# A change to a kernel

A Trainium2 kernel in Tile for eight cores. Each change is traced through the code before it is run; then its result is given, and at the end why.

## The inputs

From the reference program:

~~~python
kernel_name = 'mk_macaron_d2_jaxref_r8_5182d2'
~~~

The reference program's inputs, by name, type and shape, before any split over the cores:

~~~text
L0_attn_hidden_states: bfloat16 [2, 1024, 256]
L0_attn_Wq: bfloat16 [256, 256]
L0_attn_Wk: bfloat16 [256, 256]
L0_attn_Wv: bfloat16 [256, 256]
L0_attn_Wo: bfloat16 [256, 256]
L0_ffn_proj1: bfloat16 [1024, 256]
L0_ffn_proj1_bias: bfloat16 [1024]
L0_ffn_proj2: bfloat16 [256, 1024]
L0_ffn_proj2_bias: bfloat16 [256]
L0_ffn_gate_w: bfloat16 [256, 8]
L1_attn_Wq: bfloat16 [2048, 256]
L1_attn_Wk: bfloat16 [512, 256]
L1_attn_Wv: bfloat16 [512, 256]
L1_attn_Wo: bfloat16 [256, 2048]
L1_attn_bo: bfloat16 [256]
L1_ffn_W1: bfloat16 [6, 1024, 256]
L1_ffn_B1: bfloat16 [6, 1024]
L1_ffn_W2: bfloat16 [6, 256, 1024]
L1_ffn_B2: bfloat16 [6, 256]
L1_ffn_LN_G: bfloat16 [5, 256]
L1_ffn_LN_B: bfloat16 [5, 256]
~~~

## The kernel

This version passes the check below.

~~~python
import numpy as np
import ml_dtypes
from contextlib import ExitStack
from concourse import mybir, bass
from concourse.masks import make_identity
dt = mybir.dt
AF = mybir.ActivationFunctionType
ALU = mybir.AluOpType
AX = mybir.AxisListType
BF = dt.bfloat16
F32 = dt.float32
EPS = 1e-5
BETA = 0.5
LO, HI = 1e-20, 1e20
def input_shard_spec():
    return {}
def _tables():
    t = np.arange(8)[:, None] + 8 * np.arange(128)[None, :]
    p = np.arange(128)
    inv = 1.0 / (10000.0 ** (np.arange(0, 16, 2, dtype=np.float64) / 16.0))
    ang = t[:, None, :] * inv[p % 8][None, :, None]
    sgn = np.where(p % 16 < 8, -1.0, 1.0)[None, :, None]
    cs = np.concatenate([np.cos(ang), np.sin(ang) * sgn], axis=2).astype(np.float32)
    R, r = p // 16, p % 16
    q = np.arange(16)
    c = np.arange(8)
    m = (8 * r + R)[None, :, None] <= (8 * q[None, None, :] + c[:, None, None])
    neg = np.zeros((8, 128, 128), np.float32)
    for g in range(4):
        neg[:, 32 * g:32 * g + 16, :] = np.where(m, 0.0, -1e30).transpose(0, 2, 1)
    eye = np.tile((p[:, None] % 32 == q[None, :]).astype(np.float32), (8, 1, 4))
    hm = np.concatenate([p[:, None] // 16 == c[None, :], (p[:, None] // 16) % 2 == np.arange(2)[None, :]],
                        axis=1).astype(np.float32)
    key = (128 * np.arange(8)[:, None, None] + 8 * np.arange(16)[None, None, :]
           + np.arange(8)[None, :, None]).reshape(-1)
    full = (key[None, None, :] <= t[:, :, None]).astype(ml_dtypes.bfloat16)
    f32 = np.concatenate([cs, np.tile(hm, (8, 1, 1))], axis=2)
    eye1 = np.tile(np.repeat((p[:, None] == q[None, :]).astype(np.float32), 4, axis=1), (8, 1, 1))
    b16 = np.concatenate([neg, eye, eye1], axis=2).astype(ml_dtypes.bfloat16)
    tab = np.concatenate([f32, np.ascontiguousarray(b16).view(np.float32)], axis=2)
    return np.ascontiguousarray(tab), full
def kernel(tc, ins, outs):
    nc = tc.nc
    out = outs[0]
    V, S, G, T = nc.vector, nc.scalar, nc.gpsimd, nc.tensor
    tab_np, full_np = _tables()
    tab_d = nc.inline_tensor(tab_np, name="tables")
    full_d = nc.inline_tensor(full_np, name="full_mask")
    GRP = [list(range(8))]
    with tc.sbuf_pool(name="const", bufs=1) as cp, \
            tc.sbuf_pool(name="work", bufs=2) as wp, \
            tc.psum_pool(name="psum", bufs=1) as pp, \
            tc.manual_schedule(engines={mybir.EngineType.Pool, mybir.EngineType.PE, mybir.EngineType.SP,
                                        mybir.EngineType.Activation, mybir.EngineType.DVE}):
        ab = {"es": ExitStack()}
        def banks(nm):
            ab["es"].close()
            ab["es"] = ExitStack()
            ab["pool"] = ab["es"].enter_context(tc.psum_pool(name=nm, bufs=1))
        def A(shape):
            return ab["pool"].tile(shape, F32, name="A", tag="A", bufs=4)
        def A2():
            return ab["pool"].tile([128, 2, 512], F32, name="AA", tag="AA", bufs=2)
        banks("psA0")
        def Y(shape, dtype=F32):
            return pp.tile(shape, dtype, name="Y", tag="Y", bufs=2)
        def TP(shape, dtype=BF):
            return pp.tile(shape, dtype, name="T", tag="T", bufs=2)
        def W(shape, dtype, tag, bufs=2):
            return wp.tile(shape, dtype, name=tag, tag=tag, bufs=bufs)
        es0 = ExitStack()
        ap0 = es0.enter_context(tc.sbuf_pool(name="a0", bufs=1))
        pida = nc.scalar.partition_id()
        def wT(src, kt, cols, nm, pool=cp, eng=None):
            t_ = pool.tile([128, kt, cols], BF, name=nm)
            (eng or nc.sync).dma_start_transpose(out=t_[:], in_=src[:, :])
            return t_
        xb = ap0.tile([128, 2, 256], BF, name="xb")
        Xv = ins["L0_attn_hidden_states"].rearrange("b (p j) d -> j p b d", j=8)
        nc.scalar.dma_start(out=xb[:], in_=Xv[bass.ds(pida, 1)].rearrange("j p b d -> (j p) b d"))
        wz = ap0.tile([128, 512], BF, name="wz")
        V.memset(wz[:], 0.0)
        p1r = cp.tile([128, 1024], BF, name="p1r")
        V.memset(p1r[:], 0.0)
        nc.scalar.dma_start(out=p1r[0:1, :], in_=ins["L0_ffn_proj1_bias"].rearrange("(a p) -> a p", a=1))
        b2p = cp.tile([128, 256], BF, name="b2p")
        nc.scalar.dma_start(out=b2p[:], in_=ins["L0_ffn_proj2_bias"][:].partition_broadcast(128))
        tab = cp.tile([128, 394], F32, name="tab")
        nc.scalar.dma_start(out=tab[:], in_=tab_d[bass.ds(pida, 1)].rearrange("j p f -> (j p) f"))
        cs = tab[:, 0:256].rearrange("p (a f) -> p a f", a=2)
        hm = tab[:, 256:266]
        mneg = tab[:, 266:330].bitcast(BF)
        eye = tab[:, 330:362].bitcast(BF).rearrange("p (h q) -> p h q", q=16)
        eye1 = tab[:, 362:394].bitcast(BF)
        def table(func):
            S.preload_act_table(func)
        table(AF.Gelu)
        p1T = wT(ins["L0_ffn_proj1"], 2, 1024, "p1T")
        p2T = wT(ins["L0_ffn_proj2"], 8, 256, "p2T")
        vecg = ap0.tile([20, 128], BF, name="vecg")
        nc.sync.dma_start(out=vecg[0:10], in_=ins["L1_ffn_LN_G"].rearrange("n (a p) -> (n a) p", p=128))
        nc.sync.dma_start(out=vecg[10:20], in_=ins["L1_ffn_LN_B"].rearrange("n (a p) -> (n a) p", p=128))
        b1r = ap0.tile([128, 1024], BF, name="b1r")
        V.memset(b1r[:], 0.0)
        nc.sync.dma_start(out=b1r[0:6, :], in_=ins["L1_ffn_B1"][:, :])
        wkT = wT(ins["L0_attn_Wk"], 2, 256, "wkT", ap0)
        wvT = wT(ins["L0_attn_Wv"], 2, 256, "wvT", ap0)
        wqT = wT(ins["L0_attn_Wq"], 2, 256, "wqT", ap0)
        W1T = [wT(ins["L1_ffn_W1"][i], 2, 1024, f"W1T{i}") for i in range(2)]
        idn = cp.tile([128, 128], BF, name="idn")
        make_identity(nc, idn[:])
        nhalf = cp.tile([128, 1], F32, name="nhalf")
        G.memset(nhalf[:], -0.5)
        ones = cp.tile([128, 1], F32, name="ones")
        G.memset(ones[:], 1.0)
        stl = [cp.tile([128, 9], F32, name=f"st{k}") for k in range(4)]
        for k in range(4):
            V.memset(stl[k][:, 6:8], 0.0)
            V.memset(stl[k][:, 8:9], 256.0 * EPS)
        def warm(n, lhsT=None):
            for _ in range(n):
                T.matmul(out=A([128, 512])[:], lhsT=wz[:, 0:128] if lhsT is None else lhsT, rhs=wz[:],
                         start=True, stop=True)
        warm(13)
        onr = cp.tile([128, 128], BF, name="onr")
        V.memset(onr[:], 1.0)
        cnt = [0]
        x0 = [xb[:, 0, :], xb[:, 1, :]]
        xt = [[cp.tile([128, 256], F32, name=f"x{k}_{b}")[:] for b in range(2)] for k in range(3)]
        nh1 = [cp.tile([128, 256], BF, name=f"nh1_{b}") for b in range(2)]
        nb1 = [cp.tile([128, 256], BF, name=f"nb1_{b}") for b in range(2)]
        nbs = cp.tile([128, 256], BF, name="nbs")
        h1t = cp.tile([128, 8, 128], BF, name="h1t")
        def ln_stat(src):
            st = stl[cnt[0] % 4]
            cnt[0] += 1
            mv = W([128, 2], F32, "mv", 4)
            rs = W([128, 1], F32, "rs", 4)
            V.bn_stats(out=st[:, 0:6], in_=src)
            V.bn_aggr(out=mv[:], in_=st[:])
            G.tensor_tensor(out=rs[:], in0=mv[:, 1:2], in1=nhalf[:], op=ALU.pow)
            if GAP:
                GAP.pop(0)()
            return mv, rs
        def ln_norm(src, mv, rs, nh=None):
            if nh is None:
                nh = W([128, 256], BF, "nh", 4)
            V.tensor_scalar(out=nh[:], in0=src, scalar1=mv[:, 0:1], scalar2=rs[:],
                            op0=ALU.subtract, op1=ALU.mult)
            return nh
        def ln_hat(src, nh=None):
            return ln_norm(src, *ln_stat(src), nh)
        def to_T(nh, dst):
            evac(trans(nh), dst, None)
        def evac(tp, dst=None, off=BETA):
            if dst is None:
                dst = W([128, 2, 128], BF, "nT")[:]
            if off is None:
                V.tensor_copy(out=dst, in_=tp[:])
            else:
                V.tensor_scalar(out=dst, in0=tp[:], scalar1=off, scalar2=None, op0=ALU.add)
            return dst
        def trans(nh):
            tp = TP([128, 2, 128])
            for k in range(2):
                T.transpose(out=tp[:, k, :], in_=nh[:, k * 128:(k + 1) * 128], identity=idn[:])
            return tp
        def mm1(nT, w1, brow=None, hT=None, hook=None):
            if hT is None:
                hT = W([128, 8, 128], BF, "hT", 3)
            for half in range(2):
                ps = A([128, 4, 128])
                for j in range(4):
                    hc = half * 4 + j
                    hs = slice(hc * 128, (hc + 1) * 128)
                    for k in range(2):
                        T.matmul(out=ps[:, j, :], lhsT=w1[:, k, hs], rhs=nT[:, k, :],
                                 start=k == 0, stop=k == 1 and brow is None)
                    if brow is not None:
                        T.matmul(out=ps[:, j, :], lhsT=brow[:, hs], rhs=onr[:], start=False, stop=True)
                if half == 0 and hook is not None:
                    hook()
                for j in range(0, 4, 2):
                    S.activation(out=hT[:, 4 * half + j:4 * half + j + 2, :], in_=ps[:, j:j + 2, :], func=AF.Gelu)
            return hT
        def mm2a(hT, w2, nb):
            y = Y([128, 256])
            T.matmul(out=y[:], lhsT=idn[:], rhs=nb, start=True, stop=False)
            for hc in range(5):
                T.matmul(out=y[:], lhsT=hT[:, hc, :], rhs=w2[:, hc, :], start=False, stop=False)
            return y
        def mm2b(y, hT, w2):
            for hc in range(5, 8):
                T.matmul(out=y[:], lhsT=hT[:, hc, :], rhs=w2[:, hc, :], start=False, stop=hc == 7)
        st_ = [{}, {}]
        GAP = []
        def ready(t):
            d = st_[t]
            d["nT"] = evac(trans(d["nh"]), None, d["off"])
            if d.get("nbl") is not None:
                d.pop("nbl")()
        def half_step(t, w1, w2, post, other=None):
            d = st_[t]
            hT = mm1(d["nT"], w1, p1r if w1 is p1T else None)
            y = mm2a(hT, w2, d["nb"])
            if other is not None:
                other()
            mm2b(y, hT, w2)
            post(t, y)
        def post_mid(i, nh_out=None, nb_out=None):
            def f(t, y):
                d = st_[t]
                nh = ln_hat(y[:], None if nh_out is None else nh_out[t])
                nb = W([128, 256], BF, "nb", 4) if nb_out is None else nb_out[t]
                V.tensor_tensor(out=nb[:], in0=nh[:], in1=G_b[:, i, :], op=ALU.mult)
                d.update(nh=nh, nb=nb[:], off=BETA)
                add = lambda: V.tensor_tensor(out=nb[:], in0=nb[:], in1=LB1[:, i, :], op=ALU.add)
                if nb_out is None:
                    d["nbl"] = add
                else:
                    add()
            return f
        def start1(t, src, nh_out=None, nb_out=None):
            d = st_[t]
            nh = ln_hat(src, nh_out)
            nb = W([128, 256], BF, "nb", 4) if nb_out is None else nb_out
            V.tensor_tensor(out=nb[:], in0=nh[:], in1=B2_0[:], op=ALU.add)
            d.update(nh=nh, nb=nb[:], off=BETA)
        def resid(dst, src):
            def f(t, y):
                V.scalar_tensor_tensor(out=dst[t], in0=y[:], scalar=0.5, in1=src[t], op0=ALU.mult, op1=ALU.add)
            return f
        def then(f, g):
            def h(t, y):
                f(t, y)
                g(t)
            return h
        def start0(t, src):
            d = st_[t]
            d.update(nh=ln_hat(src), nb=b2p[:], off=None)
        def flag_sum(sums, n):
            ok = W([128, n], F32, "ok", 1)
            V.tensor_scalar(out=ok[:], in0=sums, scalar1=LO, scalar2=None, op0=ALU.is_gt)
            V.scalar_tensor_tensor(out=ok[:], in0=sums, scalar=HI, in1=ok[:], op0=ALU.is_lt, op1=ALU.mult)
            okr = W([128, 1], F32, "okr", 1)
            V.tensor_reduce(out=okr[:], in_=ok[:], axis=AX.X, op=ALU.add)
            return okr
        def flag_reduce(okr):
            f = TP([1, 1], F32)
            T.matmul(out=f[:], lhsT=okr[:], rhs=ones[:], start=True, stop=True)
            fi = W([1, 1], dt.int32, "fi", 1)
            V.tensor_copy(out=fi[:], in_=f[:])
            return fi
        def load_flag(fi, n):
            _, (v,) = nc.values_load_multi_w_load_instructions(
                fi[:], min_val=0, max_val=n * 128, skip_runtime_bounds_check_because="a count of n*128 flags")
            return v
        def safe_head(fp, scale, nd):
            sm, p, pt, qf, kf, vf = (fp[k] for k in ("sm", "p", "pt", "qf", "kf", "vf"))
            for half in range(2):
                ps = A([128, 512])
                sl = slice(half * 512, half * 512 + 512)
                T.matmul(out=ps[:], lhsT=qf, rhs=kf[:, sl], start=True, stop=True)
                V.tensor_tensor(out=sm[:, sl], in0=ps[:], in1=m01[:, sl], op=ALU.mult)
            V.tensor_tensor(out=sm, in0=sm, in1=fp["mneg"], op=ALU.add)
            mx = W([128, 1], F32, "mx", 1)
            V.tensor_reduce(out=mx[:], in_=sm, axis=AX.X, op=ALU.max)
            V.tensor_scalar(out=sm, in0=sm, scalar1=mx[:], scalar2=None, op0=ALU.subtract)
            S.activation(out=p, in_=sm, func=AF.Exp, scale=scale)
            for half in range(2):
                tp = TP([128, 4, 128])
                for j in range(4):
                    T.transpose(out=tp[:, j, :], in_=p[:, (half * 4 + j) * 128:(half * 4 + j + 1) * 128],
                                identity=idn[:])
                V.tensor_copy(out=pt[:, half * 4:half * 4 + 4, :], in_=tp[:])
            c = Y([128, nd + 1])
            for kb in range(8):
                T.matmul(out=c[:], lhsT=pt[:, kb, :], rhs=vf[:, kb, :], start=kb == 0, stop=kb == 7)
            rc = W([128, 1], F32, "rcf", 1)
            V.reciprocal(out=rc[:], in_=c[:, nd:nd + 1])
            return c, rc
        def scratch(t0, t1, t2, t3, nd):
            fp = {"sm": t0.bitcast(F32), "kf": t1[:, 0:1024], "mneg": t1[:, 1024:2048],
                  "p": t2[:, 0:1024], "pt": t2[:, 1024:2048].rearrange("p (k f) -> p k f", f=128),
                  "qf": t3[:, 0:128], "cf": t3[:, 128:256],
                  "vf": t3[:, 256:256 + 8 * (nd + 1)].rearrange("p (k f) -> p k f", k=8)}
            V.tensor_scalar(out=fp["mneg"], in0=m01[:], scalar1=1.0, scalar2=3e38,
                            op0=ALU.subtract, op1=ALU.mult)
            return fp
        ap = ap0
        KG = ap.tile([128, 2, 8, 2, 128], BF, name="KG")
        VG = ap.tile([128, 2, 8, 272], BF, name="VG")
        P0 = [ap.tile([128, 16, 128], BF, name=f"P0_{k}") for k in range(8)]
        va = [ap.tile([128, 16, 17], BF, name=f"va{b}") for b in range(2)]
        kT = [ap.tile([128, 2, 128], BF, name=f"kT{b}") for b in range(2)]
        nTa = [ap.tile([128, 2, 128], BF, name=f"nTa{b}") for b in range(2)]
        qe = ap.tile([128, 2, 2, 2, 128], BF, name="qe")
        KB = ap.tile([128, 2, 2, 8, 8, 16], BF, name="KB")
        sums0 = ap.tile([128, 2, 16], F32, name="sums0")
        ctx0 = ap.tile([128, 2, 256], BF, name="ctx0")
        wkR = ap.tile([128, 2, 256], BF, name="wkR")
        wqR = ap.tile([128, 2, 256], BF, name="wqR")
        for b in range(2):
            G.memset(va[b][:, :, 16:17], 1.0)
        for kb in range(1, 6):
            G.memset(P0[kb][:, :, 0:16 * kb], 0.0)
        xa = xt[0]
        def rot(dst, src, f=G.tensor_copy):
            d4 = dst[:].rearrange("p k (h t e) -> p (k h) t e", t=2, e=8)
            s4 = src[:].rearrange("p k (h t e) -> p (k h) t e", t=2, e=8)
            for tw in range(2):
                f(out=d4[:, :, tw, :], in_=s4[:, :, 1 - tw, :])
        gT = cp.tile([128, 2, 6], F32, name="gT")
        lT = cp.tile([128, 2, 6], F32, name="lT")
        Lm = ap0.tile([128, 12, 128], BF, name="Lm")
        sel = ap0.tile([128, 6, 128], BF, name="sel")
        def prep_vec():
            gps = TP([128, 20])
            T.transpose(out=gps[:], in_=vecg[:], identity=idn[:20, :20])
            V.memset(gT[:, :, 0:1], 1.0)
            V.memset(lT[:, :, 0:1], -1.0 / 256.0)
            for k in range(2):
                V.tensor_copy(out=gT[:, k, 1:6], in_=gps[:, k:10:2])
                V.scalar_tensor_tensor(out=lT[:, k, 1:6], in0=gps[:, 10 + k:20:2], scalar=1.0 / BETA,
                                       in1=gT[:, k, 1:6], op0=ALU.mult, op1=ALU.subtract)
            V.tensor_scalar(out=lT[:, :, 1:6], in0=lT[:, :, 1:6], scalar1=1.0 / 256.0, scalar2=None, op0=ALU.mult)
            V.tensor_copy(out=Lm[:], in_=lT[:].rearrange("p k n -> p (k n)").unsqueeze(2).to_broadcast([128, 12, 128]))
            V.tensor_scalar(out=sel[:], in0=idn[:, 0:6].unsqueeze(2).to_broadcast([128, 6, 128]),
                            scalar1=1.0 / (256.0 * BETA), scalar2=None, op0=ALU.mult)
        AS = [ap0.tile([128, 2, 512], BF, name=f"AS{i}") for i in range(2)]
        def prep_pe(i, half, alloc):
            sl = slice(half * 512, half * 512 + 512)
            aps = alloc()
            for k in range(2):
                T.matmul(out=aps[:], lhsT=Lm[:, 6 * k + i, :], rhs=W1T[i][:, k, sl], start=k == 0, stop=False)
                yield None
            T.matmul(out=aps[:], lhsT=sel[:, i, :], rhs=b1r[:, sl], start=False, stop=True)
            yield aps
        def prep_dv(i, half, src, ks=(0, 1)):
            sl = slice(half * 512, half * 512 + 512)
            for k in ks:
                V.scalar_tensor_tensor(out=W1T[i][:, k, sl], in0=W1T[i][:, k, sl], scalar=gT[:, k, i:i + 1],
                                       in1=src, op0=ALU.mult, op1=ALU.add)
        def prep_act(i, half, dst):
            for aps in prep_pe(i, half, lambda: A([128, 512])):
                pass
            S.copy(out=dst, in_=aps[:])
        def prep_all():
            for i in range(2, 5):
                for half in range(2):
                    for aps in prep_pe(i, half, lambda: TP([128, 512], F32)):
                        if aps is not None:
                            prep_dv(i, half, aps[:])
                        yield
        PIECES = prep_all()
        def pieces(n):
            for _ in range(n):
                next(PIECES, None)
        cosb = cs[:, 0, :].unsqueeze(1).to_broadcast([128, 2, 128])
        sinb = cs[:, 1, :].unsqueeze(1).to_broadcast([128, 2, 128])
        def rope_mm(w, wr, nT, ps):
            for i, ww in enumerate((w, wr)):
                for d in range(2):
                    for k in range(2):
                        T.matmul(out=ps[:, i * 2 + d, :], lhsT=ww[:, k, d * 128:(d + 1) * 128],
                                 rhs=nT[:, k, :], start=k == 0, stop=k == 1)
        def rope_dve(ps, dst):
            t1 = W([128, 2, 128], F32, "rt1")
            t2 = W([128, 2, 128], F32, "rt2")
            V.tensor_tensor(out=t1[:], in0=ps[:, 0:2, :], in1=cosb, op=ALU.mult)
            V.tensor_tensor(out=t2[:], in0=ps[:, 2:4, :], in1=sinb, op=ALU.mult)
            V.tensor_tensor(out=dst, in0=t1[:], in1=t2[:], op=ALU.add)
        fin = then(resid(xa, x0), lambda t: st_[t].update(nh=ln_hat(xa[t])))
        start0(0, x0[0])
        ready(0)
        warm(2)
        start0(1, x0[1])
        h0 = mm1(st_[0]["nT"], p1T, p1r)
        prep_vec()
        rot(wkR, wkT)
        y0 = mm2a(h0, p2T, b2p[:])
        ready(1)
        mm2b(y0, h0, p2T)
        fin(0, y0)
        h1 = mm1(st_[1]["nT"], p1T, p1r)
        rot(wqR, wqT, S.copy)
        table(AF.Exp)
        to_T(st_[0]["nh"], nTa[0][:])
        y1 = mm2a(h1, p2T, b2p[:])
        mm2b(y1, h1, p2T)
        V.scalar_tensor_tensor(out=xa[1], in0=y1[:], scalar=0.5, in1=x0[1], op0=ALU.mult, op1=ALU.add)
        lnx = ln_stat(xa[1])
        with tc.collective(replica_groups=GRP, shared_outs=[KG[:], VG[:]], sems=4) as cc:
            incs = []
            def send0(b):
                incs.append(cc.remote_dma_broadcast_einops(
                    KG[:, b], kT[b][:], remote_sem=cc.sems[2 * b], repeat="R p b f -> S p R b f"))
                n = 0
                for a in range(8):
                    n += cc.remote_dma_broadcast_einops(
                        VG[:, b, a, :], va[b][16 * a:16 * a + 16].rearrange("p h e -> p (h e)"),
                        remote_sem=cc.sems[2 * b + 1], repeat="R r f -> S (R r) f")
                incs.append(n)
            def kv0(b):
                ps = A([128, 4, 128])
                rope_mm(wkT, wkR, nTa[b], ps)
                pv = A([128, 256])[:]
                for k in range(2):
                    T.matmul(out=pv, lhsT=nTa[b][:, k, :], rhs=wvT[:, k, :], start=k == 0, stop=k == 1)
                S.copy(out=va[b][:, :, 0:16], in_=pv.rearrange("p (h e) -> p h e", e=16))
                rope_dve(ps, kT[b][:])
            def q0m(b):
                ps = A([128, 4, 128])
                rope_mm(wqT, wqR, nTa[b], ps)
                return ps
            def q0v(b, ps):
                q_ = W([128, 2, 128], BF, "q")
                rope_dve(ps, q_[:])
                for v_ in range(2):
                    V.tensor_scalar(out=qe[:, b, :, v_, :], in0=q_[:], scalar1=hm[:, 8 + v_:9 + v_], scalar2=None,
                                    op0=ALU.mult)
            kv0(0)
            send0(0)
            qp = q0m(0)
            prep_act(0, 0, AS[0][:, 0, :])
            to_T(ln_norm(xa[1], *lnx), nTa[1][:])
            q0v(0, qp)
            kv0(1)
            send0(1)
            prep_act(0, 1, AS[0][:, 1, :])
            qp1 = q0m(1)
            for half in range(2):
                prep_act(1, half, AS[1][:, half, :])
            warm(2)
            for kb in range(6, 8):
                G.memset(P0[kb][:, :, 0:16 * kb], 0.0)
            for b in range(2):
                cc.wait_inc(cc.sems[2 * b], incs[2 * b], acquire=[KG[:, b]])
                cc.wait_inc(cc.sems[2 * b + 1], incs[2 * b + 1], acquire=[VG[:, b]])
        m01 = cp.tile([128, 1024], BF, name="m01")
        pids = nc.sync.partition_id()
        W2T = []
        for i in range(2, 6):
            W1T.append(wT(ins["L1_ffn_W1"][i], 2, 1024, f"W1T{i}"))
        woT = wT(ins["L0_attn_Wo"], 2, 256, "woT", ap0)
        B2_b = ap0.tile([128, 6, 256], BF, name="B2_b")
        nc.sync.dma_start(out=B2_b[:], in_=ins["L1_ffn_B2"][:, :].partition_broadcast(128))
        G_b = cp.tile([128, 5, 256], BF, name="G_b")
        nc.sync.dma_start(out=G_b[:], in_=ins["L1_ffn_LN_G"][:, :].partition_broadcast(128))
        LB1 = cp.tile([128, 5, 256], BF, name="LB1")
        nc.sync.dma_start(out=LB1[:], in_=ins["L1_ffn_LN_B"][:, :].partition_broadcast(128))
        for i in range(6):
            W2T.append(wT(ins["L1_ffn_W2"][i], 8, 256, f"W2T{i}"))
        wk1 = wT(ins["L1_attn_Wk"], 2, 512, "wk1")
        wv1 = wT(ins["L1_attn_Wv"], 2, 512, "wv1")
        wq1 = wT(ins["L1_attn_Wq"], 2, 2048, "wq1")
        wo1 = wT(ins["L1_attn_Wo"], 16, 256, "wo1")
        nc.sync.dma_start(out=m01[:], in_=full_d[bass.ds(pids, 1)].rearrange("j p f -> (j p) f"))
        bo_b = cp.tile([128, 256], BF, name="bo_b")
        nc.sync.dma_start(out=bo_b[:], in_=ins["L1_attn_bo"][:].partition_broadcast(128))
        B2_0 = cp.tile([128, 256], BF, name="B2_0")
        xc, xd = xt[1], xt[2]
        def wo0(b, cT=None):
            if cT is None:
                cT = evac(trans(ctx0[:, b]), None, None)
            y = Y([128, 256])
            for k in range(2):
                T.matmul(out=y[:], lhsT=cT[:, k, :], rhs=woT[:, k, :], start=k == 0, stop=k == 1)
            V.tensor_tensor(out=xc[b], in0=y[:], in1=xa[b], op=ALU.add)
        SEQ = [(b, kbs) for b in range(2) for kbs in ((0,), (1,), (2,), (3,), (4, 5), (6, 7))]
        NS = len(SEQ)
        AT = {}
        def kb_copy(b):
            for d in range(2):
                V.tensor_copy(out=KB[:, b, d].rearrange("p k R r -> p R k r"),
                              in_=KG[:, b, :, d, :].rearrange("p R (k r) -> p R k r", r=16))
        def qk(s_, i):
            b, kbs = SEQ[s_]
            pa = AT[s_, i] = A2()
            off = 0
            for kb in kbs:
                n = 128 - 16 * kb
                for d in range(2):
                    for gi in range(2):
                        rows = slice(64 * i + 32 * gi, 64 * i + 32 * gi + 32)
                        T.matmul(out=pa[:, gi, off + 2 * d * n:off + 2 * d * n + 2 * n],
                                 lhsT=KB[rows, b, d, kb].rearrange("p R r -> p (R r)"),
                                 rhs=qe[rows, b, d, :, 16 * kb:128], start=d == 0 and off == 0, stop=False,
                                 skip_group_check=True)
                for gi in range(2):
                    rows = slice(64 * i + 32 * gi, 64 * i + 32 * gi + 32)
                    o_ = pa[:, gi, off:off + 4 * n].rearrange("p (h q) -> p h q", q=n)[:, :, 0:16]
                    T.matmul(out=o_, lhsT=mneg[rows, :], rhs=eye[rows], start=False, stop=True,
                             skip_group_check=True)
                off += 4 * n
            off = 0
            for kb in kbs:
                n = 128 - 16 * kb
                S.activation(out=P0[kb][:, 8 * i:8 * i + 8, 16 * kb:128].rearrange("p (g h) q -> p g h q", g=2),
                             in_=pa[:, :, off:off + 4 * n].rearrange("p g (h q) -> p g h q", q=n),
                             func=AF.Exp, scale=0.25)
                off += 4 * n
        def pv(s_, i):
            b, kbs = SEQ[s_]
            if kbs[0] == 0 and i == 0:
                AT[b] = Y([128, 512])
            C = AT[b]
            for kb in kbs:
                for hp in range(8 * i, 8 * i + 8):
                    h = hp % 4 // 2 * 8 + hp // 4 * 2 + hp % 2
                    T.matmul(out=C[:, 17 * h:17 * h + 17], lhsT=P0[kb][:, hp, :],
                             rhs=VG[:, b, kb, 17 * h:17 * h + 17],
                             start=(kb == 0 and hp == 0), stop=(kb == 7 and hp == 15), skip_group_check=True)
        def ctx_out(b):
            Cv = AT[b][:, 0:272].rearrange("p (h e) -> p h e", e=17)
            rc = sums0[:, b, :]
            V.reciprocal(out=rc, in_=Cv[:, :, 16])
            V.tensor_tensor(out=ctx0[:, b].rearrange("p (h e) -> p h e", e=16), in0=Cv[:, :, 0:16],
                            in1=rc.unsqueeze(2).to_broadcast([128, 16, 16]), op=ALU.mult)
        fin0 = then(resid(xd, xc), lambda t: start1(t, xd[t], nh1[t], nb1[t]))
        def front0(hook, mid, post):
            h0 = mm1(st_[0]["nT"], p1T, p1r, None, hook)
            mid()
            y0 = mm2a(h0, p2T, b2p[:])
            post()
            mm2b(y0, h0, p2T)
            fin0(0, y0)
            mm1(st_[1]["nT"], p1T, p1r, h1t)
        def tail0a():
            AT["c"] = evac(trans(ctx0[:, 0]), None, None)
        def tail0b():
            wo0(0, AT["c"])
            AT["ln"] = ln_stat(xc[0])
        def tail0c():
            st_[0].update(nh=ln_norm(xc[0], *AT["ln"]), nb=b2p[:], off=None)
        EXTRA = {(1, 1): lambda: kb_copy(1), (5, 1): lambda: ctx_out(0), (6, 0): tail0a, (6, 1): tail0b,
                 (7, 1): tail0c, (8, 1): lambda: ready(0)}
        NPC = (0, 0, 0, 0, 1, 1, 2, 2, 2, 1, 1, 0)
        kb_copy(0)
        q0v(1, qp1)
        banks("psB")
        qk(0, 0)
        qk(0, 1)
        for i in range(2):
            for half in range(2):
                prep_dv(i, half, AS[i][:, half, :])
        for s_ in range(NS):
            for i in range(2):
                if s_ + 1 < NS:
                    qk(s_ + 1, i)
                pv(s_, i)
                if (s_, i) in EXTRA:
                    EXTRA[s_, i]()
                pieces(NPC[s_])
        G.tensor_copy(out=B2_0[:], in_=B2_b[:, 0, :])
        G.tensor_tensor(out=LB1[:], in0=LB1[:], in1=B2_b[:, 1:6, :], op=ALU.add)
        banks("psA1")
        table(AF.Gelu)
        ctx_out(1)
        def tail1a():
            AT["c"] = evac(trans(ctx0[:, 1]), None, None)
        def tail1b():
            wo0(1, AT["c"])
            ln = ln_stat(xc[1])
            AT["ok"] = flag_sum(sums0[:].rearrange("p b h -> p (b h)"), 32)
            st_[1].update(nh=ln_norm(xc[1], *ln), nb=b2p[:], off=None)
        A5 = cp.tile([128, 2, 512], BF, name="A5")
        def tail1c():
            for half in range(2):
                prep_act(5, half, A5[:, half, :])
            ready(1)
            AT["fi"] = flag_reduce(AT["ok"])
        front0(tail1a, tail1b, tail1c)
        fi = AT["fi"]
        v = load_flag(fi, 32)
        with tc.If(v != 32 * 128, preferred_fallthrough_block=False):
            fp = scratch(*[P0[k][:].rearrange("p h q -> p (h q)") for k in range(4)], 16)
            with tc.For_i(0, 2) as lb:
                with tc.For_i(0, 2) as ld:
                    V.tensor_copy(out=fp["kf"], in_=KB[:, bass.ds(lb, 1), bass.ds(ld, 1)]
                                  .rearrange("p b d k R r -> p (b d k R r)"))
                    with tc.For_i(0, 8) as lh:
                        qv = [qe[:, bass.ds(lb, 1), bass.ds(ld, 1), v_, :].rearrange("p b d q -> p (b d q)")
                              for v_ in range(2)]
                        V.tensor_tensor(out=fp["qf"], in0=qv[0], in1=qv[1], op=ALU.add)
                        V.tensor_tensor(out=fp["qf"], in0=fp["qf"],
                                        in1=hm[:, bass.ds(lh, 1)].to_broadcast([128, 128]), op=ALU.mult)
                        V.tensor_copy(out=fp["vf"], in_=VG[:, bass.ds(lb, 1), :, bass.ds((ld * 8 + lh) * 17, 17)]
                                      .rearrange("p b k e -> p (b k) e"))
                        c, rcf = safe_head(fp, 0.25, 16)
                        V.tensor_scalar(out=ctx0[:, bass.ds(lb, 1), bass.ds((ld * 8 + lh) * 16, 16)]
                                        .rearrange("p b e -> p (b e)"), in0=c[:, 0:16],
                                        scalar1=rcf[:], scalar2=None, op0=ALU.mult)
            for b in range(2):
                wo0(b)
            start0(0, xc[0])
            ready(0)
            front0(None, lambda: start0(1, xc[1]), lambda: ready(1))
        es0.close()
        xe, xf = xt[0], xt[1]
        ap = cp
        es1 = ExitStack()
        ap = es1.enter_context(tc.sbuf_pool(name="a1", bufs=1))
        KG = ap.tile([128, 2, 8, 4, 128], BF, name="K1G")
        VG = ap.tile([128, 2, 8, 516], BF, name="V1G")
        RO, RS = [], []
        o = 0
        for kb in range(8):
            RO.append(o)
            RS.append(4 * (128 - 32 * (kb // 2)))
            o += RS[-1]
        NP = 3
        P1 = [ap.tile([128, o], BF, name=f"P1_{k}") for k in range(NP)]
        va = [ap.tile([128, 4, 129], BF, name=f"va1_{b}") for b in range(2)]
        nT2 = ap.tile([128, 2, 2, 128], BF, name="nT2")
        kT = [ap.tile([128, 4, 128], BF, name=f"k1T{b}") for b in range(2)]
        Q1 = ap.tile([128, 4, 2, 128, 4], BF, name="Q1")
        KB = ap.tile([128, 2, 4, 8, 8, 16], BF, name="KB1")
        sums1 = ap.tile([128, 8, 4], F32, name="sums1")
        cT1 = ap.tile([128, 4, 2, 128, 4], BF, name="cT1")
        def kv1(b):
            ps = A([128, 4, 128])
            for j in range(4):
                for k in range(2):
                    T.matmul(out=ps[:, j, :], lhsT=wk1[:, k, j * 128:(j + 1) * 128], rhs=nT2[:, k, b, :],
                             start=k == 0, stop=k == 1)
            V.tensor_copy(out=kT[b][:], in_=ps[:])
            pv = A([128, 4, 128])
            for k in range(2):
                T.matmul(out=pv[:], lhsT=nT2[:, k, b, :], rhs=wv1[:, k, :], start=k == 0, stop=k == 1)
            S.copy(out=va[b][:, :, 0:128], in_=pv[:])
        def q1(b, kv, eng):
            ps = A([128, 4, 128])
            for g in range(4):
                h = kv * 4 + g
                for k in range(2):
                    T.matmul(out=ps[:, g, :], lhsT=wq1[:, k, h * 128:(h + 1) * 128], rhs=nT2[:, k, b, :],
                             start=k == 0, stop=k == 1)
            eng(out=Q1[:, kv, b].rearrange("p q g -> p g q"), in_=ps[:])
        y1 = mm2a(h1t, p2T, b2p[:])
        ready(0)
        mm2b(y1, h1t, p2T)
        fin0(1, y1)
        with tc.collective(replica_groups=GRP, shared_outs=[KG[:], VG[:]], sems=4) as cc:
            incs = []
            def send1(b):
                incs.append(cc.remote_dma_broadcast_einops(
                    KG[:, b], kT[b][:], remote_sem=cc.sems[2 * b], repeat="R p b f -> S p R b f"))
                n = 0
                for a in range(8):
                    n += cc.remote_dma_broadcast_einops(
                        VG[:, b, a, :], va[b][16 * a:16 * a + 16].rearrange("p h e -> p (h e)"),
                        remote_sem=cc.sems[2 * b + 1], repeat="R r f -> S (R r) f")
                incs.append(n)
            for b in range(2):
                G.memset(va[b][:, :, 128:129], 1.0)
            for k in range(NP):
                for kb in range(1, 8, 2):
                    G.memset(P1[k][:, RO[kb]:RO[kb] + 64], 0.0)
            fin = then(resid(xe, xd), lambda t: st_[t].update(nh=ln_hat(xe[t])))
            for i in range(6):
                if i == 0:
                    GAP.extend(lambda h=h, k=k: prep_dv(5, h, A5[:, h, :], (k,)) for h in range(2) for k in range(2))
                pf = post_mid(i) if i < 5 else fin
                half_step(0, W1T[i], W2T[i], pf, lambda: ready(1))
                half_step(1, W1T[i], W2T[i], pf,
                          (lambda: ready(0)) if i < 5 else (lambda: to_T(st_[0]["nh"], nT2[:, :, 0, :])))
            table(AF.Exp)
            kv1(0)
            send1(0)
            q1(0, 0, S.copy)
            q1(0, 1, S.copy)
            to_T(st_[1]["nh"], nT2[:, :, 1, :])
            kv1(1)
            send1(1)
            q1(0, 2, S.copy)
            q1(0, 3, V.tensor_copy)
            q1(1, 0, S.copy)
            q1(1, 1, S.copy)
            for b in range(2):
                cc.wait_inc(cc.sems[2 * b], incs[2 * b], acquire=[KG[:, b]])
                cc.wait_inc(cc.sems[2 * b + 1], incs[2 * b + 1], acquire=[VG[:, b]])
        def wo1a(b, lo, hi, y=None):
            if y is None:
                y = Y([128, 256])
            for h in range(lo, hi):
                T.matmul(out=y[:], lhsT=cT1[:, h // 4, b, :, h % 4], rhs=wo1[:, h, :],
                         start=h == 0, stop=h == 15)
            return y
        def wo1f(b):
            xp = W([128, 256], F32, "xp")
            V.tensor_tensor(out=xp[:], in0=xe[b], in1=bo_b[:], op=ALU.add)
            y = wo1a(b, 0, 16)
            V.tensor_tensor(out=xf[b], in0=y[:], in1=xp[:], op=ALU.add)
        def kb1(u):
            b, kv = divmod(u, 4)
            V.tensor_copy(out=KB[:, b, kv].rearrange("p k R r -> p R k r"),
                          in_=KG[:, b, :, kv, :].rearrange("p R (k r) -> p R k r", r=16))
        def qk1(u, kb):
            b, kv = divmod(u, 4)
            n = 4 * (128 - 16 * kb)
            ps = A([128, 512])[:, 0:n]
            T.matmul(out=ps, lhsT=KB[:, b, kv, kb].rearrange("p R r -> p (R r)"),
                     rhs=Q1[:, kv, b, 16 * kb:128, :], start=True, stop=False, skip_group_check=True)
            T.matmul(out=ps[:, 0:64], lhsT=mneg, rhs=eye1, start=False, stop=True, skip_group_check=True)
            o = RO[kb] + 64 * (kb % 2)
            S.activation(out=P1[u % NP][:, o:o + n], in_=ps, func=AF.Exp)
        CT = {}
        def pv1(u, m, lo, hi):
            b, kv = divmod(u, 4)
            if m % 2 == 0 and lo == 0:
                CT[m // 2] = Y([128, 2, 129])
            C = CT[m // 2]
            for kb in range(lo, hi):
                o = RO[kb] + (m - kb // 2) * 128
                T.matmul(out=C[:, m % 2, :], lhsT=P1[u % NP][:, o:o + 128], rhs=VG[:, b, kb, 129 * kv:129 * kv + 129],
                         start=kb == 0, stop=kb == 2 * m + 1)
        def ev1(u, mm):
            if mm == 0:
                CT["x"] = W([128, 4, 128], BF, "ctx1")
            C = CT[mm]
            rc = sums1[:, u, 2 * mm:2 * mm + 2]
            V.reciprocal(out=rc, in_=C[:, :, 128])
            V.tensor_tensor(out=CT["x"][:, 2 * mm:2 * mm + 2, :], in0=C[:, :, 0:128],
                            in1=rc.unsqueeze(2).to_broadcast([128, 2, 128]), op=ALU.mult)
        def tr1(u, mm):
            b, kv = divmod(u, 4)
            if mm == 0:
                CT["t"] = TP([128, 4, 128])
            tp = CT["t"]
            for m in range(2 * mm, 2 * mm + 2):
                T.transpose(out=tp[:, m, :], in_=CT["x"][:, m, :], identity=idn[:])
            if mm == 1:
                V.tensor_copy(out=cT1[:, kv, b].rearrange("p q g -> p (q g)"),
                              in_=tp[:].rearrange("p m f -> p (m f)"))
        PV = {0: ((0, 0, 2),), 1: ((1, 0, 4),), 2: ((2, 0, 3),), 3: ((2, 3, 6),), 4: ((3, 0, 3),), 5: ((3, 3, 6),),
              6: ((3, 6, 8),), 7: ()}
        def step1(u, kb):
            if 0 <= u < 8:
                for a in PV[kb]:
                    pv1(u, *a)
                if kb == 1:
                    ev1(u, 0)
                if kb == 6:
                    ev1(u, 1)
                if kb == 5:
                    tr1(u, 0)
            if kb == 0 and 0 <= u - 1 < 8:
                tr1(u - 1, 1)
        kb1(0)
        for u in range(8):
            for kb in range(8):
                qk1(u, kb)
                step1(u - 1, kb)
                if kb == 2 and u + 1 < 8:
                    kb1(u + 1)
                if u == 0 and kb in (1, 3):
                    q1(1, 2 + kb // 2, V.tensor_copy)
                if u == 5 and kb == 3:
                    wo1f(0)
                if u == 6 and kb == 2:
                    start1(0, xf[0])
                if u == 7 and kb == 3:
                    ready(0)
        table(AF.Gelu)
        for kb in range(8):
            step1(7, kb)
        xp1 = W([128, 256], F32, "xp")
        V.tensor_tensor(out=xp1[:], in0=xe[1], in1=bo_b[:], op=ALU.add)
        yw = wo1a(1, 0, 12)
        step1(8, 0)
        h0 = mm1(st_[0]["nT"], W1T[0], None, None, lambda: wo1a(1, 12, 16, yw))
        def front1(mid, h0, post):
            mid()
            y0 = mm2a(h0, W2T[0], st_[0]["nb"])
            post()
            mm2b(y0, h0, W2T[0])
            post_mid(0, nh1, nb1)(0, y0)
            mm1(st_[1]["nT"], W1T[0], None, h1t)
        def mid1():
            V.tensor_tensor(out=xf[1], in0=yw[:], in1=xp1[:], op=ALU.add)
            ln = ln_stat(xf[1])
            AT["ok"] = flag_sum(sums1[:].rearrange("p b h -> p (b h)"), 32)
            nh = ln_norm(xf[1], *ln)
            V.tensor_tensor(out=nbs[:], in0=nh[:], in1=B2_0[:], op=ALU.add)
            st_[1].update(nh=nh, nb=nbs[:], off=BETA)
        def post1():
            ready(1)
            AT["fi"] = flag_reduce(AT["ok"])
        front1(mid1, h0, post1)
        fi = AT["fi"]
        v = load_flag(fi, 32)
        with tc.If(v != 32 * 128, preferred_fallthrough_block=False):
            fp = scratch(*[P1[k][:, 0:2048] for k in range(3)], KG[:, 0].rearrange("p a b c -> p (a b c)"), 128)
            with tc.For_i(0, 2) as lb:
                with tc.For_i(0, 4) as lk:
                    V.tensor_copy(out=fp["kf"], in_=KB[:, bass.ds(lb, 1), bass.ds(lk, 1)]
                                  .rearrange("p b d k R r -> p (b d k R r)"))
                    V.tensor_copy(out=fp["vf"], in_=VG[:, bass.ds(lb, 1), :, bass.ds(lk * 129, 129)]
                                  .rearrange("p b k e -> p (b k) e"))
                    with tc.For_i(0, 4) as lg:
                        V.tensor_copy(out=fp["qf"], in_=Q1[:, bass.ds(lk, 1), bass.ds(lb, 1), :, bass.ds(lg, 1)]
                                      .rearrange("p k b q g -> p (k b q g)"))
                        c, rcf = safe_head(fp, 1.0, 128)
                        V.tensor_scalar(out=fp["cf"], in0=c[:, 0:128], scalar1=rcf[:], scalar2=None, op0=ALU.mult)
                        tp = TP([128, 128])
                        T.transpose(out=tp[:], in_=fp["cf"], identity=idn[:])
                        V.tensor_copy(out=cT1[:, bass.ds(lk, 1), bass.ds(lb, 1), :, bass.ds(lg, 1)]
                                      .rearrange("p k b q g -> p (k b q g)"), in_=tp[:])
            for b in range(2):
                wo1f(b)
            start1(0, xf[0])
            ready(0)
            front1(lambda: start1(1, xf[1], None, nbs), mm1(st_[0]["nT"], W1T[0]), lambda: ready(1))
        es1.close()
        esf = ExitStack()
        fpool = esf.enter_context(tc.sbuf_pool(name="fin", bufs=1))
        ob = [fpool.tile([128, 256], BF, name=f"ob{b}") for b in range(2)]
        OG = [fpool.tile([128, 8, 256], BF, name=f"OG{b}") for b in range(2)]
        ov = out.rearrange("b (p j) d -> b p j d", j=8)
        with tc.collective(replica_groups=GRP, shared_outs=[OG[0][:], OG[1][:]], sems=2) as cc:
            y1 = mm2a(h1t, W2T[0], nbs[:])
            ready(0)
            mm2b(y1, h1t, W2T[0])
            post_mid(0)(1, y1)
            for i in range(1, 6):
                pf = post_mid(i) if i < 5 else resid([o_[:] for o_ in ob], xf)
                half_step(0, W1T[i], W2T[i], pf, lambda: ready(1))
                half_step(1, W1T[i], W2T[i], pf, (lambda: ready(0)) if i < 5 else None)
            for b in range(2):
                inc = cc.remote_dma_broadcast_einops(OG[b][:], ob[b][:], remote_sem=cc.sems[b],
                                                     repeat="R p f -> S p R f")
            for b in range(2):
                cc.wait_inc(cc.sems[b], inc, acquire=[OG[b][:]])
                (nc.sync if b == 0 else nc.scalar).dma_start(out=ov[b], in_=OG[b][:])
        esf.close()
        ab["es"].close()
~~~

## The check

Each version is built for the chip and then run in the instruction-level simulator with its race detector on. The run must end, and the outputs must be finite and agree with the reference within bounds. A version can fail by a data race, a semaphore race, a deadlock, NaN or inf, wrong values, a read of memory that it has not written, or a refusal by the build. The simulator fills memory that was never written with NaN and refuses most reads of bytes that still belong to an earlier tile. Tile gives a tile its slot at its first write; tiles of one tag take their slots in the order in which the code first writes them, while other ready work may be reordered; a deadlock over slots is found when the kernel is built. The race detector takes semaphore waits and drains, with what follows from them, as order. Queue order serves between TensorE's matmuls and transposes, except in the row-tile case below; on another engine it does not order a compute instruction's write after an earlier compute instruction's read, whatever the distance. It also counts as data races, when nothing orders them, two engines on one PSUM bank and 32-partition quadrant, reads included; two matmuls from different row tiles of one tiling mode into one bank and quadrant; and two Pool instructions in which different Q7 cores both read or both write the same 16 partitions, the cores being counted from each operand's start partition. A wait on an engine's compute instruction covers its earlier compute instructions. Most reads of SBUF or PSUM bytes last written under another tensor's name are refused, padding included.

## Change 1, to the kernel above

~~~diff
--- before.py
+++ after.py
@@ -220,9 +220,9 @@
                 else:
                     add()
             return f
-        def start1(t, src, nh_out=None, nb_out=None):
+        def start1(t, src, nh_out=None, nb_out=None, st=None):
             d = st_[t]
-            nh = ln_hat(src, nh_out)
+            nh = ln_norm(src, *(st or ln_stat(src)), nh_out)
             nb = W([128, 256], BF, "nb", 4) if nb_out is None else nb_out
             V.tensor_tensor(out=nb[:], in0=nh[:], in1=B2_0[:], op=ALU.add)
             d.update(nh=nh, nb=nb[:], off=BETA)
@@ -717,11 +717,11 @@
                          start=kb == 0, stop=kb == 2 * m + 1)
         def ev1(u, mm):
             if mm == 0:
-                CT["x"] = W([128, 4, 128], BF, "ctx1")
+                CT["x", u] = W([128, 4, 128], BF, "ctx1")
             C = CT[mm]
             rc = sums1[:, u, 2 * mm:2 * mm + 2]
             V.reciprocal(out=rc, in_=C[:, :, 128])
-            V.tensor_tensor(out=CT["x"][:, 2 * mm:2 * mm + 2, :], in0=C[:, :, 0:128],
+            V.tensor_tensor(out=CT["x", u][:, 2 * mm:2 * mm + 2, :], in0=C[:, :, 0:128],
                             in1=rc.unsqueeze(2).to_broadcast([128, 2, 128]), op=ALU.mult)
         def tr1(u, mm):
             b, kv = divmod(u, 4)
@@ -729,7 +729,7 @@
                 CT["t"] = TP([128, 4, 128])
             tp = CT["t"]
             for m in range(2 * mm, 2 * mm + 2):
-                T.transpose(out=tp[:, m, :], in_=CT["x"][:, m, :], identity=idn[:])
+                T.transpose(out=tp[:, m, :], in_=CT["x", u][:, m, :], identity=idn[:])
             if mm == 1:
                 V.tensor_copy(out=cT1[:, kv, b].rearrange("p q g -> p (q g)"),
                               in_=tp[:].rearrange("p m f -> p (m f)"))
@@ -745,7 +745,7 @@
                     ev1(u, 1)
                 if kb == 5:
                     tr1(u, 0)
-            if kb == 0 and 0 <= u - 1 < 8:
+            if kb == 2 and 0 <= u - 1 < 7:
                 tr1(u - 1, 1)
         kb1(0)
         for u in range(8):
@@ -759,7 +759,9 @@
                 if u == 5 and kb == 3:
                     wo1f(0)
                 if u == 6 and kb == 2:
-                    start1(0, xf[0])
+                    AT["ln"] = ln_stat(xf[0])
+                if u == 6 and kb == 4:
+                    start1(0, xf[0], st=AT["ln"])
                 if u == 7 and kb == 3:
                     ready(0)
         table(AF.Gelu)
@@ -768,7 +770,7 @@
         xp1 = W([128, 256], F32, "xp")
         V.tensor_tensor(out=xp1[:], in0=xe[1], in1=bo_b[:], op=ALU.add)
         yw = wo1a(1, 0, 12)
-        step1(8, 0)
+        tr1(7, 1)
         h0 = mm1(st_[0]["nT"], W1T[0], None, None, lambda: wo1a(1, 12, 16, yw))
         def front1(mid, h0, post):
             mid()
~~~

### Trace

1. The hunks in order.
 - `start1` gains `st=None` and calls `ln_norm(src, *(st or ln_stat(src)), nh_out)` instead of `ln_hat`. It touches tags `mv`, `rs`, `nh` and `nb`.
 - `ev1` keys its SBUF tile as `CT["x", u]` (tag `ctx1`, 2 slots).
 - `tr1` reads that key. The PSUM tile stays under `CT["t"]` (tag `T`, 2 slots).
 - `step1` moves `tr1(u - 1, 1)` from kb 0 to kb 2 and narrows the range to `u - 1 < 7`.
 - The attention loop splits `start1(0, xf[0])`: `ln_stat` at u=6, kb=2, the rest at u=6, kb=4, through `AT["ln"]`.
 - The tail replaces `step1(8, 0)` with `tr1(7, 1)`.

2. `start1`. `ln_stat` returns `mv, rs`, a two-element tuple, so `st or ...` takes it as true and does not compute the statistics again. The positional call becomes `ln_norm(src, mv, rs, nh_out)`, matching `def ln_norm(src, mv, rs, nh=None)`. Old callers, `start1(t, xd[t], nh1[t], nb1[t])` and `start1(1, xf[1], None, nbs)`, leave `st` as None and get `ln_stat(src)`, which is what `ln_hat` did. No change there.

3. Moved transpose, first trips. The loop calls `step1(u - 1, kb)`. At loop u=1 this is step1(0, kb): kb=1 gives ev1(0,0), kb=2 tests `0 <= -1` and does nothing, kb=5 gives tr1(0,0), kb=6 gives ev1(0,1). At loop u=2, step1(1,1) runs ev1(1,0), and then step1(1,2) runs tr1(0,1).
 Question: does ev1(1,0) replace the tile that tr1(0,1) still needs? With the old key "x" it would, since ev1 now comes before the second half of the transpose. The new key gives `CT["x", 0]` to tr1(0,1) and `CT["x", 1]` to ev1(1,0), so each reads its own tile.

4. Slots of `ctx1`. Does two suffice? Tile 0 is first written at step1(0,1), tile 1 at step1(1,1), tile 2 at step1(2,1). Tile 2 takes tile 0's slot, and the last read of tile 0 is tr1(0,1) at step1(1,2), earlier in the code by seven kb steps. Middle trip: tile 5 at step1(5,1) needs tile 3, last read at step1(4,2). Last: tile 7 at step1(7,1) needs tile 5, last read at step1(6,2). The DVE write waits on a PE transpose that stands earlier in PE order, and that transpose depends on ev1 work that is earlier still. No cycle arises.

5. Slots of `T` and the single key `CT["t"]`. tr1(u,0) sets it at step1(u,5); tr1(u,1) uses it at step1(u+1,2); the next setter is tr1(u+1,0) at step1(u+1,5). The tile is therefore still the right one.
 Is there another `T` tile in between? At u=7, kb=3 `ready(0)` calls `trans`. By then tr1(5,1) has been issued with its evacuating copy at step1(6,2), kb=2 of the same trip. The next is tr1(6,0) at kb=5, taking the slot of tr1(5,·)'s tile, whose last reader, `V.tensor_copy(out=cT1...)`, is past. In the tail, tr1(7,0) at step1(7,5) takes `ready(0)`'s slot, read long before. `ready(1)` in `post1` comes after tr1(7,1). The slots suffice.

6. PSUM contents. tr1(u,0) writes blocks m=0,1 and tr1(u,1) writes m=2,3 of one [128, 4, 128] bf16 bank. The Trainium skill's PSUM page says a 2-byte transpose clears bits for the bank but not data, and never accumulates, so blocks 0,1 survive three more kb steps. Each block is 128 elements with unit step, so its pairs fill aligned words. The only other engine on that bank is DVE, whose copy follows the mm=1 transposes as a tracked read after write.

7. Source completeness. tr1(u,1) reads blocks 2,3, written by ev1(u,1) at step1(u,6) from `CT[1]` after pv1's m=3 ends with `(3, 6, 8)`. All of that precedes step1(u+1,2). `CT[1]` is replaced at step1(u+1,2) by `pv1(2, 0, 3)`, but tr1 reads the SBUF tile, not `CT[1]`. Every block is written before it is read.

8. Consumers of `cT1`. Does the two-step delay overtake `wo1f(0)`? It runs at loop u=5, kb=3 and reads b=0, kv 0 to 3, that is units 0 to 3. Unit 3 finishes with tr1(3,1) in step1(4,2), which is loop u=5, kb=2: one step earlier. This is the tightest margin, and it holds in program order, where Tile adds the DVE-to-PE wait.
 `wo1a(1, 0, 12)` reads b=1, kv 0 to 2, that is units 4, 5 and 6. Unit 6 finishes in step1(7,2), where `0 <= 6 < 7` holds, inside the tail loop before `yw`. Unit 7 finishes in the explicit `tr1(7, 1)`, and heads 12 to 15 are read in the later hook of `mm1`.

9. The removed `step1(8, 0)`. In it `0 <= u < 8` was false, so only tr1(7,1) ran. With the narrowed range no unit is transposed twice: units 0 to 6 through step1(1..7, 2), unit 7 once by hand. The count is eight.

10. Split statistics. `ln_stat(xf[0])` at u=6, kb=2 follows `wo1f(0)` at u=5, which writes `xf[0]`. Between kb=2 and kb=4 no other `ln_stat` runs, so `mv` and `rs` (4 slots each) and `AT["ln"]` are untouched. `GAP` held four entries and twelve layer calls to `ln_stat` emptied it, so nothing is popped here. The Pool power result reaches the DVE `tensor_scalar` through the tracked tile `rs`. The earlier `AT["ln"]` from `tail0b` was used up in `tail0c`.

11. `ready(0)` at u=7, kb=3 reads `d["nh"]`, set at u=6, kb=4 by `start1`. Any older `nbl` was popped by `ready`, and `start1` sets none. `h0 = mm1(st_[0]["nT"], ...)` then finds the right tile.

12. PSUM tag `Y`. The order of its first writes is unchanged: at loop u=5 `CT[1]` of unit 4 comes at kb=2, then `wo1f(0)`'s tile takes the slot of `CT[0]`, read by ev1(4,0) at kb=1. The moved transposes take no `Y` tile. The fallback branch calls `wo1f` and `start1` in their old forms, and reads `KB`, `Q1` and `VG`, which no hunk touches.

13. Weighing. No slot cycle, no lost tile, no early read of `cT1` and no operand new to an engine was found. The riskiest access is tr1(u-1,1) reading its context tile after the next unit's first write. The key `CT["x", u]` with two `ctx1` slots closes it, and `wo1f(0)` is closed by kb=2 preceding kb=3. The forecast is a pass.

Verdict before the run: it passes the check (chance of passing: 95 in 100).

### Result

The version passed the check.

## Why change 1 passed

A near version produced NaN or inf:

~~~text
concourse.bass_interp.WorkerFailure: Worker process crashed during simulation: 1 (exit code 1), 2 (exit code 1), 3 (exit code 1), 4 (exit code 1), 5 (exit code 1), 6 (exit code 1), 7 (exit code 1)
Worker 1 raised bass_rust.NonfiniteError: T_2319 has 32768 nan elements, 50%
(The other workers' errors are in this exception's `raised`, and on stderr.)
~~~

From that version to this one:

~~~diff
--- before.py
+++ after.py
@@ -718,9 +718,9 @@
         def ev1(u, mm):
             if mm == 0:
-                CT["x"] = W([128, 4, 128], BF, "ctx1")
+                CT["x", u] = W([128, 4, 128], BF, "ctx1")
             C = CT[mm]
             rc = sums1[:, u, 2 * mm:2 * mm + 2]
             V.reciprocal(out=rc, in_=C[:, :, 128])
-            V.tensor_tensor(out=CT["x"][:, 2 * mm:2 * mm + 2, :], in0=C[:, :, 0:128],
+            V.tensor_tensor(out=CT["x", u][:, 2 * mm:2 * mm + 2, :], in0=C[:, :, 0:128],
                             in1=rc.unsqueeze(2).to_broadcast([128, 2, 128]), op=ALU.mult)
         def tr1(u, mm):
@@ -730,5 +730,5 @@
             tp = CT["t"]
             for m in range(2 * mm, 2 * mm + 2):
-                T.transpose(out=tp[:, m, :], in_=CT["x"][:, m, :], identity=idn[:])
+                T.transpose(out=tp[:, m, :], in_=CT["x", u][:, m, :], identity=idn[:])
             if mm == 1:
                 V.tensor_copy(out=cT1[:, kv, b].rearrange("p q g -> p (q g)"),
~~~

The place where the change could most easily have broken is the moved `tr1(u - 1, 1)`. At kb 2 it runs after `ev1(u, 0)`, which `step1` issues at kb 1 for the next unit and which allocates a new `ctx1` tile. The transpose must still read blocks 2 and 3 of the previous unit's tile.

`CT["x", u]` keeps that right. `tr1(0, 1)` reads the tile of unit 0 although unit 1's tile already exists, and the two `ctx1` slots hold both until the transpose is done.

The near version differs only in that key. There `CT["x"]` already names unit 1's tile when `tr1(0, 1)` runs, and only blocks 0 and 1 of it have been written; blocks 2 and 3 wait for `ev1(1, 1)` at kb 6. The transposes read those unwritten blocks. The message reports 32768 NaN elements, 50%, in `T_2319`: two of four blocks of 128 × 128 in a [128, 4, 128] tile of tag `T`. That the first such tile is unit 0's is likely; the message names only the tile.

The deciding rule comes from the code, namely which tile the dictionary key names at the time of the call, together with the simulator's NaN fill.

On a chip. No chip run of this version is shown, and a pass in the simulator leaves that open.

The trace in hindsight. The forecast was right. Step 3 decided it: with the old key `ev1(1, 0)` replaces the tile first, with the new key each unit keeps its own; the near version's NaN confirms this. Step 4's "earlier in the code by seven kb steps" recounts correctly: from `step1(1,2)` to `step1(2,1)`, with eight kb steps per unit, it is seven. Step 6 is false in "three more kb steps": from `tr1(u, 0)` at `step1(u, 5)` to `tr1(u, 1)` at `step1(u + 1, 2)` it is five, two more than before the change; its conclusion does not rest on the count. The margin for `wo1f(0)` in step 8, kb 2 before kb 3, also recounts correctly. The pass settles, for the simulator, the slot doubts of steps 4, 5 and 12 and the split statistics of step 10.

To carry over. When a read is moved past the next iteration's allocation under the same Python name, check which tile the name denotes at the new place, and that the tag has enough slots to keep the older tile alive.
